# A change to a kernel

A Trainium2 kernel in raw Bass. Each change is traced through the code before it is run; then its result is given, and at the end why.

## The inputs

The reference program's inputs, by name, type and shape:

~~~text
x: float32 [6250, 256]
src: int32 [100000]
dst: int32 [100000]
L0_gnn_W: float32 [256, 256]
L0_gnn_att_src: float32 [8, 32]
L0_gnn_att_dst: float32 [8, 32]
L0_gnn_bias: float32 [256]
L0_mix_wq: float32 [256, 256]
L0_mix_bq: float32 [256]
L0_mix_wk: float32 [256, 256]
L0_mix_bk: float32 [256]
L0_mix_wv: float32 [256, 256]
L0_mix_bv: float32 [256]
L0_mix_wo: float32 [256, 256]
L0_mix_bo: float32 [256]
L0_ffn_Wr: float32 [256, 8]
L0_ffn_br: float32 [8]
L0_ffn_W1: float32 [8, 256, 512]
L0_ffn_b1: float32 [8, 512]
L0_ffn_W2: float32 [8, 512, 256]
L0_ffn_b2: float32 [8, 256]
L0_ffn_gamma: float32 [256]
L0_ffn_beta: float32 [256]
~~~

## The kernel

This version passes the check below. Parts that the changes do not touch are left out, as marked.

~~~python
from contextlib import ExitStack
import concourse.bass as bass
from concourse import mybir
F32 = mybir.dt.float32
I32 = mybir.dt.int32
BF16 = mybir.dt.bfloat16
ALU = mybir.AluOpType
ACT = mybir.ActivationFunctionType
AX_X = mybir.AxisListType.X
P = 128
N, D = 6250, 256
HEADS, FH = 8, 32
EDGES = 100000
# ... lines 14 to 22 left out
NT = -(-N // P)
# ... lines 24 to 27 left out
HW = D + 2 * HEADS
QUAD = 4
BODY = 4 * QUAD
ET = 784
EP = ET * P
STEPS = ET + NT - 1
BODIES = STEPS // BODY
SC = -(-STEPS // P)
SW = SC * P
WHOLE = EDGES // P
NB = NT - 1
CH = 112
CL = EP // CH
SUMS = (0, 1, 3, 4)
AD_AT = 448
# ... lines 43 to 48 stand in the diff
              gamma, beta, out, table, src_pad, dst_pad, asrc_tab, smax_tab, xn_d, xa_d, dst_rows, spread):
    with ExitStack() as ctx:
        def sb(name, shape, dt=F32):
            return ctx.enter_context(nc.sbuf_tensor(name, shape, dt))
        def sem(name):
            return ctx.enter_context(nc.semaphore(name))
        bank = [ctx.enter_context(nc.psum_tensor(f"bank{i}", [P, 512], F32)) for i in range(8)]
        xT = sb("xT", [P, C * NP])
        xTv = xT[:].rearrange("p (c n) -> p c n", c=C)
        acc = sb("acc", [P, NT * ROW])
        accx = acc[:, 0:NT * D].rearrange("p (n f) -> p n f", f=D)
        accv = acc[:].rearrange("p (n f) -> p n f", f=ROW)
        aa = sb("aa", [P, NT * 24])
        aav = aa[:].rearrange("p (n k) -> p n k", k=24)
        mr = sb("mr", [P, NT * 2])
        mrv = mr[:].rearrange("p (n k) -> p n k", k=2)
        ident = sb("ident", [P, P])
        iota_f = sb("iota_f", [P, P])
        ones = sb("ones", [P, P])
        zeros = sb("zeros", [P, D])
        headmask = sb("headmask", [P, P])
# ... lines 70 to 76 stand in the diff
        bet = sb("bet", [P, D])
        wrs = sb("wrs", [P, C, EXPERTS])
        brow_aa = sb("brow_aa", [1, SW], I32)
        brow_acc = sb("brow_acc", [1, SW], I32)
        dl = sb("dl", [P, SW])
        srci = sb("srci", [P, SW], I32)
        idx = sb("idx", [P, BODY], I32)
        kb = sb("kb", [P, C, HEADS])
        m_sb = sb("m_sb", [P, C, D])
# ... lines 86 to 92 stand in the diff
        def area(size, parts=P, ints=False):
            a = at[0]
            at[0] += size
# ... lines 96 to 102 stand in the diff
        pad_i = area(2 * (EP - EDGES), 1, True).rearrange("p (k e) -> p k e", k=2)
        rows_i = area(2 * SW, ints=True).rearrange("p (k c e) -> p k c e", k=2, c=SC)
        rows_f = area(2 * SW).rearrange("p (k c e) -> p k c e", k=2, c=SC)
        dlb = area(SW // 2).bitcast(BF16).rearrange("p (c e) -> p c e", c=SC)
        stats = area(48).rearrange("p (t k) -> p t k", k=6)
        mv = [area(16).rearrange("p (t k) -> p t k", k=2) for _ in range(2)]
        rstd = [area(8) for _ in range(2)]
        attb = area(2 * D).rearrange("p (k f) -> p k f", k=2)
        xs = [area(D) for _ in range(2)]
# ... lines 112 to 118 stand in the diff
        oh = [area(QUAD * P).rearrange("p (t d) -> p t d", t=QUAD) for _ in range(4)]
        oht = [area(QUAD * P).rearrange("p (t e) -> p t e", t=QUAD) for _ in range(2)]
        away = [area(QUAD * P).rearrange("p (t d) -> p t d", t=QUAD) for _ in range(2)]
        dlr = area(BODY * P // 2).bitcast(BF16).rearrange("p (t e) -> p t e", t=BODY)
        et, el = area(QUAD * HEADS).rearrange("p (t k) -> p t k", t=QUAD), area(QUAD * HEADS).rearrange("p (t k) -> p t k", t=QUAD)
        eu = [area(QUAD * HEADS).rearrange("p (t k) -> p t k", t=QUAD) for _ in range(2)]
        ev = area(QUAD * HEADS).rearrange("p (t k) -> p t k", t=QUAD)
        kxs = area(2 * D).rearrange("p (c n) -> p c n", c=C)
        ea, eb, ph, qn = area(2 * D), area(2 * D), area(2 * D), area(2 * D)
        xg = area(2 * D).rearrange("p (t f) -> p t f", f=D)
        xr, xo = area(2 * D).rearrange("p (t f) -> p t f", f=D), area(2 * D).rearrange("p (t f) -> p t f", f=D)
        rq, rq2, rqx = area(16), area(16), area(2 * D)
        kvg, ksum = area(C * D).rearrange("p (m f) -> p m f", m=C), area(C)
        gT, kvm, ksr = area(C * D), area(C * P).rearrange("p (m f) -> p m f", m=C), area(D, 1)
        at[0] = 0
        ys = [area(2 * D).rearrange("p (t f) -> p t f", f=D) for _ in range(2)]
        xa = [area(2 * D).rearrange("p (t f) -> p t f", f=D) for _ in range(2)]
        st2 = area(12).rearrange("p (t k) -> p t k", k=6)
        ab2 = [area(4).rearrange("p (t k) -> p t k", k=2) for _ in range(2)]
        mv2 = [area(4).rearrange("p (t k) -> p t k", k=2) for _ in range(2)]
# ... lines 139 to 146 left out
        zt, ot = ([area(D) for _ in range(2)] for _ in range(2))
        yb = [dl[:, D * k:D * k + D] for k in range(2)]
        st3, mv3 = area(6), area(2)
        const, ld, pads, padded, wts, w_att = (sem(n) for n in ("const", "ld", "pads", "padded", "weights", "w_att"))
        setup_dve, setup_pe, rows_got, watt = (sem(n) for n in ("setup_dve", "setup_pe", "rows_got", "watt"))
        x_in, x_rest = [sem(f"x_in{i}") for i in range(2)], sem("x_rest")
        rstd_made, rstd2_made, rstd3_made = (sem(n) for n in ("rstd_made", "rstd2_made", "rstd3_made"))
        stat, xs_made, xn_made, xs_turned, xts_out, xts_kept = (sem(n) for n in ("stat", "xs_made", "xn_made", "xs_turned", "xts_out", "xts_kept"))
        h_made, ht_out, aa_kept, gen_zero = (sem(n) for n in ("h_made", "ht_out", "aa_kept", "gen_zero"))
        xn_stored = [sem(f"xn_stored{i}") for i in range(2)]
        stored = [sem(f"table_stored{i}") for i in range(2)]
        rows_turned, srci_made, shift_dve, shift_pe, sm_ready, shift_ready = (sem(n) for n in ("rows_turned", "srci_made", "shift_dve", "shift_pe", "sm_ready", "shift_ready"))
# ... lines 159 to 165 stand in the diff
        added = [sem(f"added{t}") for t in range(QUAD)]
        et_made, el_made, away_made, dlr_used, ksum_added, dlb_made, dst_rows_out = (
            sem(n) for n in ("et_made", "el_made", "away_made", "dlr_used", "ksum_added", "dlb_made", "dst_rows_out"))
        dlr_in = [sem(f"dlr_in{j}") for j in range(4)]
        got = [sem(f"gathered{i}") for i in range(BODY)]
        xg_in, kx_out, k_made, k_out, phi_made, g_made = (sem(n) for n in ("xg_in", "kx_out", "k_made", "k_out", "phi_made", "g_made"))
        m_dve, m_pe = sem("m_dve"), sem("m_pe")
        xr_in, q_made, q_out, phiq_made, norm_made, norm_dve, rq_made, rqx_made, rq_spread, qn_made, att_made, xo_made, xo_stored, xo_free = (
            sem(n) for n in ("xr_in", "q_made", "q_out", "phiq_made", "norm_made", "norm_dve", "rq_made", "rqx_made",
                             "rq_spread", "qn_made", "att_made", "xo_made", "xo_stored", "xo_free"))
        den_done, x1_dve, x1_scaled, ab_made, x1_made, y_made, y_turned, y_out, y_used = (sem(n) for n in ("den_done", "x1_dve", "x1_scaled", "ab_made", "x1_made", "y_made", "y_turned", "y_out", "y_used"))
        xa_in = [sem(f"xa_in{i}") for i in range(2)]
        route_dve, route_pe, route_act, picked, w1_in, w2_in, w2_scaled = (
            sem(n) for n in ("route_dve", "route_pe", "route_act", "picked", "w1_in", "w2_in", "w2_scaled"))
        hid_made, hid_out, moe_made, yb_made, yb_full, z_made, z_dve, zn_made, zg_made, out_made = (
            sem(n) for n in ("hid_made", "hid_out", "moe_made", "yb_made", "yb_full", "z_made", "z_dve", "zn_made", "zg_made", "out_made"))
        out_stored = [sem(f"out_stored{i}") for i in range(2)]
# ... lines 183 to 195 left out
        def exact_maxima_pool(pool):
            dst_flat, src_flat = dst_pad.rearrange("t e -> (t e)"), src_pad.rearrange("t e -> (t e)")
            pool.wait_ge(zeroed, 7)
# ... lines 199 to 207 left out
            pool.sem_inc(gen_pool, 1)
# ... lines 209 to 219 left out
            pool.sem_inc(gen_pool, 1)
# ... lines 221 to 240 left out
        def exact_maxima_dve(dve, linker):
# ... lines 242 to 251 left out
            then(dve.tensor_copy(ends[:, 1, :], f_dst[:, CL - 1:CL].broadcast_to([CH, HEADS])))
            dve.tensor_copy(ends[:, 2, :], f_dst[:, 0:1].broadcast_to([CH, HEADS]))
# ... lines 254 to 277 left out
        settled = sem("settled")
        def settle(eng):
            eng.sem_inc(settled, 1)
        def blocks_of(engine, starts, width, k, n):
            return nc.values_load_multi_w_load_instructions(
                starts[0:1, bass.ds(k, n)], engines=[engine], min_val=0, max_val=NB * width,
                skip_runtime_bounds_check_because="a block is the sum of NB comparisons, times width")[1]
        def rows_of(t, i, n=1):
            return t[bass.ds(i * P, n * P), :].rearrange("(n p) f -> p n f", p=P)
        @block.sync
        def _(sp):
            with nc.allow_non_contiguous_dma(reason="the last destination of each edge tile"):
                sp.dma_start(ld_i, dst[0:WHOLE * P].rearrange("(t e) -> e t", e=P)[P - 1:P, :]).then_inc(ld, 16)
            for k in range(2):
                sp.dma_start(accx[:, 8 * k:8 * k + 8, :], rows_of(x, 8 * k, 8)).then_inc(x_in[k], 16)
            for k, (a, b) in enumerate(((src, src_pad), (dst, dst_pad))):
                flat = b.rearrange("t e -> (t e)")
                sp.dma_start(flat[0:EDGES].rearrange("(a b) -> a b", a=32), a.rearrange("(a b) -> a b", a=32)).then_inc(padded, 16)
                if k == 0:
                    sp.wait_ge(pads, 2)
# ... lines 298 to 305 stand in the diff
                sp.dma_start(t[:], w.rearrange("(a f) -> a f", a=1).broadcast_to([P, D])).then_inc(out_stored[k], 16)
            for k, w in enumerate((g_as, g_ad)):
                sp.dma_start(attb[:, k, :], w.rearrange("(a h) f -> a (h f)", a=1).broadcast_to([P, D])).then_inc(stored[k], 16)
            sp.dma_start(accx[:, 16:NT - 1, :], rows_of(x, 16, NT - 17)).then_inc(x_rest, 16)
            sp.wait_ge(const, CONSTS)
            sp.dma_start(accx[0:LAST, NT - 1, :], x[(NT - 1) * P:N, :]).then_inc(x_rest, 16)
            def store(u, h):
                g = 2 * u + h
                sp.wait_ge(ht_out, 8 * (g + 1) + 2)
                sp.dma_start(rows_of(table, 8 * g, 8), ht[:, 8 * h:8 * h + 8, 0:ROW]).then_inc(stored[h], 16)
                sp.wait_ge(xn_made, 8 * (g + 1))
                sp.wait_ge(xn_stored[h], 16 * u + 16)
                sp.dma_start(rows_of(xn_d, 8 * g, 8), accx[:, bass.ds(8 * g, 8), :]).then_inc(xn_stored[h], 16)
            for h in range(2):
                sp.sem_inc(xn_stored[h], 16)
# ... lines 321 to 324 left out
            sp.dma_start(table[(NT - 1) * P:NP, :], ht[:, 0, 0:ROW]).then_inc(stored[0], 16)
# ... lines 326 to 338 left out
            def att(r, w=2):
                sp.wait_ge(xo_made, r + 1)
                if w == 2:
                    sp.dma_start(xr, rows_of(x, 2 * r, 2)).then_inc(xr_in, 16)
                else:
                    sp.dma_start(xr[0:LAST, 0, :], x[(NT - 1) * P:N, :]).then_inc(xr_in, 16)
                sp.wait_ge(xo_made, r + 2)
                if w == 2:
                    sp.dma_start(rows_of(xa_d, 2 * r, 2), xo).then_inc(xo_stored, 16)
                else:
                    sp.dma_start(xa_d[(NT - 1) * P:NP, :], xo[:, 0, :]).then_inc(xo_stored, 16)
                sp.wait_ge(xo_stored, 16 * (r + 1))
                sp.sem_inc(xo_free, 1)
# ... lines 352 to 354 left out
            with sp.Fori(0, PAIRS) as r:
                att(r)
            att(PAIRS, 1)
# ... lines 358 to 369 left out
            for e in range(TOPK):
# ... lines 371 to 375 left out
                sp.dma_start(b2s[:, e, :], b2[pick, :].broadcast_to([P, D])).then_inc(w2_in, 16)
# ... lines 377 to 385 left out
        def _(pool):
            n = [0]
            def link(ins):
                n[0] += 1
                ins.then_inc(const, 1)
                pool.wait_ge(const, n[0])
            pool.memset(pad_i[:, 0, :], 0).then_inc(pads, 1)
            pool.memset(pad_i[:, 1, :], PAD_DST).then_inc(pads, 1)
            link(pool.memset(ones[:], 1.0))
            pool.memset(half[:], -0.5)
            link(pool.memset(zeros[:], 0.0))
            link(pool.memset(ident[:], 0.0))
            link(pool.affine_select(out=ident[:], in_=ident[:], compare_op=ALU.not_equal, fill=1.0, base=0,
                                    pattern=[[-1, P]], channel_multiplier=1))
            link(pool.iota(place[:], [[0, 1]], base=0, channel_multiplier=1, allow_small_or_imprecise_dtypes=True))
            link(pool.iota(bnum, [[0, 1]], base=1, channel_multiplier=1, allow_small_or_imprecise_dtypes=True))
            link(pool.iota(bthr, [[0, 1]], base=P, channel_multiplier=P, allow_small_or_imprecise_dtypes=True))
            link(pool.iota(stepk, [[1, SW]], base=0, channel_multiplier=0, allow_small_or_imprecise_dtypes=True))
            link(pool.iota(kcol, [[P, SC]], base=0, channel_multiplier=1, allow_small_or_imprecise_dtypes=True))
            link(pool.iota(iota_f[:], [[1, P]], base=0, channel_multiplier=0, allow_small_or_imprecise_dtypes=True))
            link(pool.memset(headmask[:], 0.0))
            for k in range(P // FH):
                last = pool.memset(headmask[FH * k:FH * k + FH, FH * k:FH * k + FH], 1.0)
            link(last)
            link(pool.memset(kbmask[:], 0.0))
# ... lines 411 to 413 left out
            link(last)
            link(pool.memset(accx[:, NT - 1, :], 0.0))
            assert n[0] == CONSTS, n[0]
            def deviation(g, h, width=8):
                pool.wait_ge(stat, 3 * g + 3)
                pool.tensor_tensor(rstd[h][:, 0:width], mv[h][:, 0:width, 1], half[:, 0:width], ALU.pow).then_inc(rstd_made, 1)
            for k, t in enumerate((dst_pad, src_pad)):
                deviation(k, k)
                if k == 0:
                    pool.wait_ge(setup_dve, 8)
                    pool.wait_ge(padded, 64)
                for c in range(SC):
# ... lines 426 to 432 stand in the diff
            def zero(u, h):
                pool.wait_ge(xn_stored[h], 16 * u + 32)
                g = 2 * u + h
                pool.memset(accx[:, 8 * g:8 * g + 8, :], 0.0).then_inc(zeroed, 1)
            pool.sem_inc(aa_kept, 16)
            with pool.Fori(0, 2) as u:
                for h in range(2):
                    for j in range(8):
                        keep(16 * u + 8 * h + j, 8 * h + j)
                    deviation(2 * u + 2 + h, h)
            for j in range(8):
                keep(32 + j, j)
# ... lines 445 to 455 left out
            pool.memset(acc[:, (NT - 1) * D:], 0.0).then_inc(zeroed, 1)
# ... lines 457 to 460 left out
            pool.sem_inc(sm_ready, 1)
# ... lines 462 to 471 left out
            with pool.Fori(0, BODIES) as i:
                gathers(i)
            pool.sem_inc(x1_made, 2)
# ... lines 475 to 507 left out
            pool.sem_inc(out_made, 2)
# ... lines 509 to 513 left out
        def _(act):
            act.sem_inc(xts_out, 2)
            act.sem_inc(xts_kept, 2)
            act.sem_inc(ht_out, 2)
# ... lines 518 to 523 left out
            def h_out(i, j, q, u, first):
# ... lines 525 to 528 left out
                act.copy(ht[:, j, :], bank[2 + q][:, 0:HW]).then_inc(ht_out, 1)
# ... lines 530 to 549 left out
            def load_dlr(q, j):
                act.wait_ge(dlr_used, q + 1)
                act.dma_start(dlr[:, QUAD * (j % 4):QUAD * (j % 4) + QUAD, :],
                              dst_rows[bass.ds(QUAD * q, QUAD), :].rearrange("(a t) e -> a t e", a=1).broadcast_to([P, QUAD, P])).then_inc(dlr_in[j % 4], 16)
# ... lines 554 to 558 left out
            def one_hots(q, j, u):
# ... lines 560 to 564 left out
                act.activation(oh[j % 4], away[1], ACT.Relu, bias=ones[:, 0:1], scale=-1.0).then_inc(oh_made, 1)
                act.wait_ge(dlr_used, q + 1 + 4)
                act.wait_ge(ad_made, q + 1)
                act.activation(oht[j % 2], away[0], ACT.Relu, bias=ones[:, 0:1], scale=-1.0).then_inc(oht_made, 1)
# ... lines 569 to 576 left out
            def kv_h0(r, w=2):
                n = w * P
                act.wait_ge(k_made, r + 1)
                act.copy(kxs[:, :, 0:n], xTv[:, :, bass.ds(2 * P * r, n)]).then_inc(kx_out, 1)
            def kv_h1(r, w=2):
                act.wait_ge(k_made, r + 2)
                act.wait_ge(phi_made, r + 1)
                act.activation(ea[:, 0:w * D], bank[5][:, 0:w * D], ACT.Exp)
                act.activation(eb[:, 0:w * D], bank[5][:, 0:w * D], ACT.Relu).then_inc(k_out, 1)
            def att_h0(r, w=2):
                n = w * P
                act.wait_ge(q_made, r + 1)
                act.wait_ge(phiq_made, r + 1)
                for m in range(C):
                    sl = slice(m * 2 * P, m * 2 * P + n)
                    act.activation(ea[:, sl], bank[5][:, sl], ACT.Exp, bias=bqs[:, m:m + 1])
                    last = act.activation(eb[:, sl], bank[5][:, sl], ACT.Relu, bias=bqs[:, m:m + 1])
                last.then_inc(q_out, 1)
            def att_h1(r, w=2):
                act.wait_ge(rq_made, r + 1)
                act.wait_ge(rq_spread, r + 1)
                act.copy(rqx[:, 0:w * D].rearrange("p (k f) -> p k f", f=FH),
                         rq[:, 0:w * HEADS].unsqueeze(2).broadcast_to([P, w * HEADS, FH])).then_inc(rqx_made, 1)
            def body(i, early, late, left=2):
                for j in range(4):
                    q = 4 * i + j
                    if j in early:
                        early[j]()
                    if left:
                        one_hot_far(q + 4)
                    if left or j < 2:
                        p_of(q + 2, j + 2)
                    if left:
                        stage(q + 2, j + 2)
                        one_hots(q + 4, j, i + 1)
                        if left > 1:
                            load_dlr(q + 8, j)
                    if j in late:
                        late[j]()
            act.sem_inc(dlr_used, 4)
            act.sem_inc(p_made, 2)
            act.sem_inc(oht_made, 1)
            act.sem_inc(oh_made, 1)
            act.sem_inc(k_out, 1)
            act.sem_inc(q_out, 1)
            act.wait_ge(dst_rows_out, 16)
            for q in range(4):
                load_dlr(q, q)
            for q in range(4):
                one_hot_far(q)
                one_hots(q, q, 0)
                load_dlr(q + 4, q)
                if q >= 2:
                    p_of(q - 2, q - 2)
# ... lines 631 to 643 stand in the diff
                act.copy(xTv[:, :, bass.ds(2 * P * r, w * P)],
                         bank[q][:].rearrange("p (c n) -> p c n", c=C)[:, :, 0:w * P]).then_inc(y_out, 1)
            def normalize(r, q, w=2):
                act.wait_ge(ab_made, 3 * r + 3 + 3)
                act.wait_ge(y_used, r + 1)
                for t in range(w):
                    x1 = accv[:, bass.ds(2 * r + t, 1), 0:D].rearrange("p a f -> p (a f)")
                    last = act.activation(ys[q][:, t, :], x1, ACT.Identity, bias=ab2[q][:, t, 1:2], scale=ab2[q][:, t, 0:1])
                last.then_inc(y_made, 1)
            act.sem_inc(y_out, 2)
            act.sem_inc(y_made, 2)
            normalize(0, 0)
# ... lines 656 to 672 left out
            act.sem_inc(hid_out, 4)
# ... lines 674 to 677 left out
        def _(pe):
            pe.wait_ge(const, CONSTS)
            pe.wait_ge(setup_dve, 1)
            cut = (0, 400, WHOLE)
            for k in range(2):
                last = pe.matmul(bank[k][0:NB, 0:cut[k + 1] - cut[k]], ones[0:1, 0:NB], ld_f[0:1, cut[k]:cut[k + 1]], start=True, stop=True)
            last.then_inc(setup_pe, 1)
            pe.wait_ge(setup_dve, 5)
            for k in range(2):
                pe.matmul(bank[2 + k][0:1, 0:SW // 2], ones[0:NB, 0:1], moved[:, k * SW // 2:(k + 1) * SW // 2], start=True, stop=True)
            for c in range(SC):
                last = pe.matmul(bank[4][:, c:c + 1], moved[:, c * P:c * P + P], ones[0:NB, 0:1], start=True, stop=True)
            last.then_inc(setup_pe, 1)
            pe.sem_inc(xs_turned, 2)
            pe.sem_inc(h_made, 4)
# ... lines 693 to 700 left out
            def project(i, q, k):
                pe.wait_ge(xts_out, i + 1 + 2)
                pe.wait_ge(ht_out, i + 1)
                for c in range(C):
                    last = pe.matmul(bank[2 + q][:, 0:HW], xts[k][:, c, :], wg[:, c, :], start=(c == 0), stop=(c == C - 1))
# ... lines 706 to 723 left out
            for k in (1, 0):
                for c in range(SC):
                    b = 2 * k + c // 4
                    last = pe.transpose(bank[b][:, c % 4 * P:c % 4 * P + P], rows_f[:, k, c, :], ident[:])
                last.then_inc(rows_turned, 1)
            pe.wait_ge(shift_dve, 2)
            pe.transpose(bank[4][0:16, 0:P], ext, ident[:]).then_inc(shift_pe, 1)
            pe.wait_ge(shift_dve, 4)
            pe.matmul(bank[4][:, 128:144], ones[0:16, :], exd, start=True, stop=True).then_inc(shift_pe, 1)
            pe.wait_ge(shift_dve, 8)
            general = pe.value_load(flag[0:1, 0:1], min_val=0, max_val=1)
            with pe.If(general):
                exact_maxima_pe(pe)
# ... lines 737 to 742 stand in the diff
            def spread_ad(q, j, b):
                pe.wait_ge(oht_made, q + 1 + 1)
                if not (isinstance(q, int) and q < 2):
                    pe.wait_ge(eu_made, q - 1)
                for t in range(QUAD):
                    o = AD_AT + 16 * t
                    last = pe.matmul(bank[2 if j % 2 == 0 else 7][:, o:o + 16], oht[j % 2][:, t, :], aa[:, 8:][:, bass.ds(b[t], 16)], start=True, stop=True)
                last.then_inc(ad_made, 1)
            def sum_up(q, j):
                pe.wait_ge(oh_made, q + 1 + 1)
                pe.wait_ge(weighed, q + 1)
                for t in range(QUAD):
                    pe.wait_ge(added[t], q + 4 if t < QUAD - 1 else q + 5)
                    last = pe.matmul(bank[SUMS[t]][:, 0:ROW], oh[j % 4][:, t, :], gath[:, 4 * (j % 4) + t, :], start=True, stop=True)
                last.then_inc(summed, 1)
            def kv_h0(r, ts, w=2):
                pe.wait_ge(kx_out, r + 1)
                pe.wait_ge(k_out, r + 1)
# ... lines 761 to 767 stand in the diff
                    last.then_inc(k_made, 1)
            def kv_h2(r, w=2):
                k = P if w == 2 else LAST
                pe.wait_ge(phi_made, r + 2)
                pe.wait_ge(xg_in, 16 * r + 16)
                for m in range(C):
                    for t in range(w):
                        pe.matmul(bank[6][:, m * D:m * D + D], ph[0:k, t * D + m * P:t * D + m * P + P], xg[0:k, t, :],
                                  start=False, stop=(w == 1 and m == C - 1))
                for m in range(C):
                    for t in range(w):
                        last = pe.matmul(bank[5][:, m:m + 1], ph[0:k, t * D + m * P:t * D + m * P + P], ones[0:k, 0:1],
                                         start=(t == 0), stop=(t == w - 1))
                last.then_inc(g_made, 1)
            def m_stage():
# ... lines 783 to 790 left out
                for m in range(C):
                    o = bank[5][:, m * P:m * P + P]
                    pe.matmul(o, bvs[0:1, m * P:m * P + P], ksr[0:1, m * P:m * P + P], start=True, stop=False)
# ... lines 794 to 801 left out
            def att_h0(r, w=2):
                n = w * P
                pe.wait_ge(q_out, r + 1)
                if not (isinstance(r, int) and r == 0):
                    pe.wait_ge(xo_made, r)
                for m in range(C):
                    for c in range(C):
                        last = pe.matmul(bank[5][:, m * 2 * P:m * 2 * P + n], wqs[:, c, m * P:m * P + P], xTv[:, c, bass.ds(2 * P * r, n)],
                                         start=(c == 0), stop=(c == C - 1))
                last.then_inc(q_made, 1)
            def att_h1(r, w=2):
                pe.wait_ge(phiq_made, r + 2)
                for t in range(w):
                    for m in range(C):
                        last = pe.matmul(bank[5][:, 8 * t:8 * t + 8], ph[:, m * 2 * P + t * P:m * 2 * P + t * P + P], kb[:, m, :],
                                         start=(m == 0), stop=(m == C - 1))
                last.then_inc(norm_made, 1)
            def att_h2(r, w=2):
                pe.wait_ge(rqx_made, r + 1)
                pe.wait_ge(qn_made, r + 1)
                for m in range(C):
                    for t in range(w):
                        last = pe.transpose(bank[6][:, m * 2 * P + t * P:m * 2 * P + t * P + P], rqx[:, t * D + m * P:t * D + m * P + P], ident[:])
                last.then_inc(rq_spread, 1)
            def att_h3(r, rqs, w=2):
                pe.wait_ge(qn_made, r + 2)
                pe.wait_ge(rq_made, rqs)
# ... lines 829 to 835 stand in the diff
            def body(i, hooks, last=False):
                b = blocks_of(mybir.EngineType.PE, brow_aa, 24, BODY * i + 3 * QUAD, QUAD if last else BODY)
                for j in range(4):
                    q = 4 * i + j
                    if not (last and j >= 1):
                        spread_ad(q + 3, j + 3, b[QUAD * j:QUAD * j + QUAD])
                    if not (last and j == 3):
                        sum_up(q + 1, j + 1)
                    if j in hooks:
                        hooks[j]()
            b = blocks_of(mybir.EngineType.PE, brow_aa, 24, 0, 3 * QUAD)
            for q in range(3):
                spread_ad(q, q, b[QUAD * q:QUAD * q + QUAD])
            sum_up(0, 0)
            def ks(r, w=2):
                return {2 + t: lambda t=t: kv_h0(r, (t,), w) for t in range(w)}
            body(0, ks(0))
            with pe.Fori(1, PAIRS) as i:
                body(i, {**ks(i), 1: lambda: kv_h2(i - 1)})
            body(PAIRS, {**ks(PAIRS, 1), 1: lambda: kv_h2(PAIRS - 1)})
# ... lines 856 to 868 stand in the diff
            def turn_y(r, q, w=2):
                pe.wait_ge(y_made, r + 1 + 2)
                pe.wait_ge(y_out, r + 1)
                for c in range(C):
                    for t in range(w):
                        last = pe.transpose(bank[q][:, c * D + t * P:c * D + t * P + P], ys[q][:, t, c * P:c * P + P], ident[:])
                last.then_inc(y_turned, 1)
                k = P if w == 2 else LAST
                for t in range(w):
                    last = pe.matmul(bank[2][0:1, 0:D], ones[0:k, 0:1], ys[q][0:k, t, :], start=False, stop=(w == 1))
                last.then_inc(y_used, 1)
            with pe.Fori(0, PAIRS // 2) as u:
# ... lines 881 to 884 left out
            for c in range(C):
                last = pe.matmul(bank[3][:, c:c + 1], mrow[0:1, c * P:c * P + P], ones[0:1, 0:1], start=True, stop=True)
# ... lines 887 to 892 left out
            pe.matmul(bank[3][:, 32:36], ones[0:1, :], sel, start=True, stop=True).then_inc(route_pe, 1)
# ... lines 894 to 917 left out
        def _(dve):
# ... lines 919 to 952 left out
            dve.wait_ge(const, CONSTS)
            dve.wait_ge(setup_pe, 1)
            cut = (0, 400, WHOLE)
            for k in range(2):
                last = dve.tensor_scalar(before[:, cut[k]:cut[k + 1]], bank[k][0:NB, 0:cut[k + 1] - cut[k]], bthr, None, ALU.is_lt)
            then(last)
            then(dve.tensor_reduce(cnt, before, AX_X, ALU.add))
            then(dve.tensor_add(key, cnt, bnum))
            then(dve.tensor_scalar(moved, stepk, key, None, ALU.is_ge))
            dve.wait_ge(setup_pe, 2)
            for k in range(2):
                for t, width in ((brow_aa, 24), (brow_acc, ROW)):
                    dve.tensor_scalar(t[0:1, k * SW // 2:(k + 1) * SW // 2], bank[2 + k][0:1, 0:SW // 2], float(width), None, ALU.mult)
            then(dve.tensor_copy(bcol, bank[4][:, 0:SC]))
# ... lines 967 to 969 left out
            dve.wait_ge(wts, 16 * WEIGHTS)
            for k in range(2):
                dve.wait_ge(stored[k], 16)
                last = dve.tensor_mul(prod[:, k, :, :], wg[:, :, 0:D], attb[:, k:k + 1, :].broadcast_to([P, C, D]))
# ... lines 974 to 988 left out
            dve.wait_ge(rows_got, 16 * 2 * SC)
            dve.tensor_copy(rows_f[:, 0, :, :], rows_i[:, 0, :, :])
            for c in range(SC):
# ... lines 992 to 995 left out
            for k, t in ((1, dl), (0, srci)):
                dve.wait_ge(rows_turned, 2 - k)
                dve.tensor_copy(t[:, 0:512], bank[2 * k][:])
                last = dve.tensor_copy(t[:, 512:SW], bank[2 * k + 1][:, 0:SW - 512])
# ... lines 1000 to 1011 left out
            dve.tensor_copy(sm, exb[:, 0:8].unsqueeze(1).broadcast_to([P, NT, HEADS]))
# ... lines 1013 to 1015 left out
            dve.wait_ge(zeroed, 7)
# ... lines 1017 to 1025 left out
            dve.memset(ksum, 0.0).then_inc(ksum_zero, 1)
            dve.wait_ge(ksum_zero, 1)
            for t in range(QUAD):
                dve.sem_inc(added[t], 4 if t < QUAD - 1 else 5)
            dve.sem_inc(et_made, 2)
            dve.sem_inc(el_made, 2)
            dve.sem_inc(ksum_added, 2)
            for t in (phi_made, phiq_made, qn_made, xo_made, xo_free):
                dve.sem_inc(t, 1)
            def weigh(q, j):
# ... lines 1036 to 1038 left out
                dve.tensor_mul(h, h, g[:, :, D:ROW].unsqueeze(3).broadcast_to([P, QUAD, HEADS, FH])).then_inc(weighed, 1)
# ... lines 1040 to 1066 left out
            def kv_h1(r, w=2):
                dve.wait_ge(k_out, r + 2)
                dve.wait_ge(g_made, r + 1)
                dve.scalar_tensor_tensor(out=ph[:, 0:w * D], in0=ea[:, 0:w * D], scalar=1.0, in1=eb[:, 0:w * D],
                                         op0=ALU.min, op1=ALU.add).then_inc(phi_made, 1)
            def kv_h2(r):
                dve.wait_ge(g_made, r + 2)
                dve.wait_ge(ksum_added, r + 2)
                dve.tensor_add(ksum, ksum, bank[5][:, 0:C]).then_inc(ksum_added, 1)
            def m_stage():
# ... lines 1077 to 1086 left out
                then(dve.tensor_mul(kvm, bank[5][:, 0:D].rearrange("p (m f) -> p m f", m=C), headmask[:].unsqueeze(1).broadcast_to([P, C, P])))
                dve.wait_ge(m_pe, 3)
                then(dve.tensor_copy(m_sb[:], bank[6][:].rearrange("p (m f) -> p m f", m=C)))
            def att_h1(r, w=2):
                n = w * P
                dve.wait_ge(q_out, r + 2)
                dve.wait_ge(qn_made, r + 1)
                dve.scalar_tensor_tensor(out=halves(ph, n), in0=halves(ea, n), scalar=1.0, in1=halves(eb, n),
                                         op0=ALU.min, op1=ALU.add).then_inc(phiq_made, 1)
            def att_h2(r, w=2):
                dve.wait_ge(norm_made, r + 1)
                then = linker(norm_dve, r)
                then(dve.tensor_scalar(rq2[:, 0:8 * w], bank[5][:, 0:8 * w], NORM_EPS, None, ALU.add))
                dve.reciprocal(rq[:, 0:8 * w], rq2[:, 0:8 * w]).then_inc(rq_made, 1)
            def att_h3(r, w=2):
                n = w * P
                dve.wait_ge(rq_spread, r + 2)
                dve.wait_ge(att_made, r + 1)
                dve.tensor_mul(halves(qn, n), halves(ph, n), halves(bank[6], n)).then_inc(qn_made, 1)
            def att_h4(r, w=2):
                dve.wait_ge(att_made, r + 2)
                dve.wait_ge(xr_in, 16 * r + 16)
                dve.wait_ge(xo_free, r + 1)
                dve.tensor_add(xo[:, 0:w, :], bank[5][:, 0:w * D].rearrange("p (t f) -> p t f", f=D), xr[:, 0:w, :]).then_inc(xo_made, 1)
            def body(i, hooks, last=False):
                b = blocks_of(mybir.EngineType.DVE, brow_acc, ROW, BODY * i, BODY)
                for j in range(4):
                    q = 4 * i + j
                    more = not (last and j >= 2)
                    score_and_add(q + 2 if more else None, j + 2, i + (j + 2) // 4, q, b[QUAD * j:QUAD * j + QUAD])
                    if j in hooks:
                        hooks[j]()
                    if more:
                        weigh(q + 2, j + 2)
            for q in range(2):
                score_and_add(q, q, 0, None, None)
# ... lines 1123 to 1142 stand in the diff
            then(dve.tensor_scalar(den, den, 1e-30, None, ALU.max))
            then(dve.reciprocal(den, den))
            def scale(r, w=2):
                t1 = accv[:, bass.ds(2 * r, w), :]
                h = t1[:, :, 0:D].rearrange("p t (k f) -> p t k f", f=FH)
                dve.tensor_mul(h, h, t1[:, :, D:ROW].unsqueeze(3).broadcast_to([P, w, HEADS, FH])).then_inc(x1_scaled, 1)
            def statistics2(r, q, w=2):
                then = linker(x1_dve, 3 * r)
                dve.wait_ge(x1_made, r + 1 + 2)
                settle(dve)
                for t in range(w):
                    last = dve.bn_stats(st2[:, t, :], accv[:, bass.ds(2 * r + t, 1), 0:D].rearrange("p a f -> p (a f)"))
                then(last)
# ... lines 1156 to 1169 left out
            dve.sem_inc(ab_made, 3)
# ... lines 1171 to 1202 left out
            then(dve.tensor_add(rt[:, 0:8], bank[3][0:1, 16:24], brs[:]))
# ... lines 1204 to 1227 left out
            dve.sem_inc(z_made, 2)
# ... lines 1229 to 1251 left out
_SCRATCH = [("table", (NP, ROW), F32), ("src_pad", (ET, P), I32), ("dst_pad", (ET, P), I32), ("asrc_tab", (NP, HEADS), F32),
            ("smax_tab", (NP, HEADS), F32), ("xn_d", (NP, D), F32), ("xa_d", (NP, D), F32), ("dst_rows", (SW, P), BF16)]
# ... lines 1254 to 1270 left out
~~~

## The check

Each version is built for the chip and then run in the instruction-level simulator with its race detector on. The run must end, and the outputs must be finite and agree with the reference within bounds. A version can fail by a data race, a semaphore race, a deadlock, NaN or inf, wrong values, a read of memory that it has not written, or a refusal by the build. The simulator fills memory that was never written with NaN and refuses most reads of bytes that still belong to an earlier tile.

## Change 1, to the kernel above

~~~diff
--- before.py
+++ after.py
@@ -43,6 +43,7 @@
 PAIRS = NT // 2
 FJ = HIDDEN // P
 EJ = TOPK * FJ
+THIRD = 65
 PAD_DST = NP - 1
 assert STEPS == BODIES * BODY and NT % 16 == 1 and BODIES >= 2 * PAIRS + 4 and CL % 16 == 0
 def gps_layer(nc, x, src, dst, gW, g_as, g_ad, g_bias, wq, bq, wk, bk, wv, bv, wo, bo, Wr, br, W1, b1, W2, b2,
@@ -70,7 +71,9 @@
         kbmask = sb("kbmask", [P, C, HEADS])
         wg = sb("wg", [P, C, HW])
         wqs, wks, wvs, wos = (sb(n, [P, C, D]) for n in ("wqs", "wks", "wvs", "wos"))
-        bks, bvs, bos, gbs, bsum = (sb(n, [1, D]) for n in ("bks", "bvs", "bos", "gbs", "bsum"))
+        bvs = sb("bvs", [1, D])
+        bk_parts, bsum_parts = (sb(n, [THIRD, D], BF16) for n in ("bk_parts", "bsum_parts"))
+        part_ones = sb("part_ones", [THIRD, P], BF16)
         brs = sb("brs", [1, EXPERTS])
         bqs = sb("bqs", [P, C])
         gam = sb("gam", [P, D])
@@ -86,7 +89,7 @@
         half = sb("half", [P, 8])
         place = sb("place", [P, 1])
         flag = sb("flag", [1, 1], I32)
-        WORK = 17072
+        WORK = 15760
         work = sb("work", [P, WORK])
         worki = work[:].bitcast(I32)
         at = [0]
@@ -96,7 +99,9 @@
             assert at[0] <= WORK, at[0]
             return (worki if ints else work)[0:parts, a:a + size]
         ld_i, ld_f = area(WHOLE, 1, True), area(WHOLE, 1)
-        before, stepk, moved = area(WHOLE, NB), area(SW, NB), area(SW, NB)
+        ht = area(16 * HW).rearrange("p (t f) -> p t f", f=HW)
+        htf = ht.rearrange("p t f -> p (t f)")[0:NB, :]
+        before, stepk, moved = htf[:, 0:WHOLE], htf[:, WHOLE:WHOLE + SW], htf[:, WHOLE + SW:WHOLE + 2 * SW]
         kcol, bcol, tcol, tcol_i = area(SC), area(SC), area(SC), area(SC, ints=True)
         b128 = area(SC)
         bthr, bnum, cnt, key = area(1, NB), area(1, NB), area(1, NB), area(1, NB)
@@ -112,7 +117,8 @@
         xts = [area(D).rearrange("p (c n) -> p c n", c=C) for _ in range(4)]
         prod = area(2 * C * D).rearrange("p (k c f) -> p k c f", k=2, c=C)
         ext, exb, exm, exr, exd = area(16), area(16), area(8), area(1, 16), area(16, 16)
-        ht = area(16 * HW).rearrange("p (t f) -> p t f", f=HW)
+        bks, bos, gbs, bsum, rest = (area(D, THIRD) for _ in range(5))
+        part = area(D // 2, THIRD).bitcast(BF16)
         sm = area(NT * HEADS).rearrange("p (n k) -> p n k", k=HEADS)
         at[0] = 0
         gath = area(BODY * ROW).rearrange("p (t f) -> p t f", f=ROW)
@@ -159,7 +165,7 @@
         gen_dve, gen_pe, gen_pool, gen_dma, gen_copy, gen_copy2, gen_got, gen_put, gen_scan, gen_done = (
             sem(n) for n in ("gen_dve", "gen_pe", "gen_pool", "gen_dma", "gen_copy", "gen_copy2", "gen_got", "gen_put",
                              "gen_scan", "gen_done"))
-        zeroed, ksum_zero = sem("zeroed"), sem("ksum_zero")
+        zeroed, ksum_zero, parts_made = sem("zeroed"), sem("ksum_zero"), sem("parts_made")
         idx_staged, oh_made, oht_made, ad_made, eu_made, eu_pos, p_made, weighed, summed = (
             sem(n) for n in ("idx_staged", "oh_made", "oht_made", "ad_made", "eu_made", "eu_pos", "p_made",
                              "weighed", "summed"))
@@ -298,8 +304,10 @@
                 sp.dma_start(flat[EDGES:EP].rearrange("(a b) -> a b", a=1), pad_i[:, k, :]).then_inc(padded, 16)
             for t, w in ((wg[:, :, 0:D], gW), (wks[:], wk), (wqs[:], wq), (wvs[:], wv), (wos[:], wo), (wrs[:], Wr)):
                 sp.dma_start(t, w.rearrange("(c p) f -> p c f", p=P)).then_inc(wts, 16)
-            for t, w in ((bks, bk), (bvs, bv), (bos, bo), (gbs, g_bias), (brs, br)):
+            for t, w in ((bvs, bv), (brs, br)):
                 sp.dma_start(t[:], w.rearrange("(a f) -> a f", a=1)).then_inc(wts, 16)
+            for t, w in ((bks, bk), (bos, bo), (gbs, g_bias)):
+                sp.dma_start(t, w.rearrange("(a f) -> a f", a=1).broadcast_to([THIRD, D])).then_inc(wts, 16)
             with nc.allow_non_contiguous_dma(reason="256 numbers"):
                 sp.dma_start(bqs[:], bq.rearrange("(c p) -> p c", p=P)).then_inc(wts, 16)
             for k, (t, w) in enumerate(((gam, gamma), (bet, beta))):
@@ -426,7 +434,19 @@
                     pool.indirect_dma_start(out=rows_i[:, 1 - k, c, :], out_offset=None, in_=t[:, :],
                                             in_offset=bass.IndirectOffsetOnAxis(ap=tcol_i[:, c:c + 1], axis=0)).then_inc(rows_got, 16)
             pool.wait_ge(wts, 16 * WEIGHTS)
-            pool.tensor_add(bsum[:], bos[:], gbs[:]).then_inc(const, 1)
+            link(pool.tensor_add(bsum, bos, gbs))
+            pool.memset(part_ones[:], 1.0)
+            pool.memset(bk_parts[:], 0.0)
+            link(pool.memset(bsum_parts[:], 0.0))
+            for b, parts in ((bks, bk_parts), (bsum, bsum_parts)):
+                left = b
+                for row in (0, 32, 64):
+                    link(pool.tensor_copy(part, left))
+                    link(pool.tensor_copy(parts[row:row + 1, :], part[row:row + 1, :]))
+                    if row < 64:
+                        link(pool.tensor_sub(rest, left, part))
+                        left = rest
+            pool.sem_inc(parts_made, 1)
             def keep(i, j):
                 pool.wait_ge(ht_out, i + 1 + 2)
                 pool.tensor_copy(aav[:, bass.ds(i, 1), 0:16], ht[:, j:j + 1, D:HW]).then_inc(aa_kept, 1)
@@ -631,13 +651,13 @@
                     stage(q - 2, q - 2)
             body(0, {2: lambda: kv_h0(0)}, {})
             with act.Fori(1, PAIRS) as i:
-                body(i, {0: lambda: kv_h1(i - 1), 2: lambda: kv_h0(i)}, {})
-            body(PAIRS, {0: lambda: kv_h1(PAIRS - 1), 2: lambda: kv_h0(PAIRS, 1)}, {})
-            body(PAIRS + 1, {0: lambda: kv_h1(PAIRS, 1)}, {})
+                body(i, {2: lambda: kv_h0(i)}, {0: lambda: kv_h1(i - 1)})
+            body(PAIRS, {2: lambda: kv_h0(PAIRS, 1)}, {0: lambda: kv_h1(PAIRS - 1)})
+            body(PAIRS + 1, {}, {0: lambda: kv_h1(PAIRS, 1)})
             A = PAIRS + 2
             with act.Fori(0, PAIRS) as r:
-                body(A + r, {0: lambda: att_h0(r)}, {1: lambda: att_h1(r)})
-            body(A + PAIRS, {0: lambda: att_h0(PAIRS, 1)}, {1: lambda: att_h1(PAIRS, 1)}, left=1)
+                body(A + r, {}, {0: lambda: att_h0(r), 2: lambda: att_h1(r)})
+            body(A + PAIRS, {}, {0: lambda: att_h0(PAIRS, 1), 2: lambda: att_h1(PAIRS, 1)}, left=1)
             body(BODIES - 1, {}, {}, left=0)
             def y_evac(r, q, w=2):
                 act.wait_ge(y_turned, r + 1)
@@ -737,6 +757,7 @@
             pe.wait_ge(shift_ready, 1)
             pe.sem_inc(summed, 4)
             pe.sem_inc(ad_made, 2)
+            pe.wait_ge(parts_made, 1)
             pe.matmul(bank[6][:], zeros[:, 0:P], zeros[:].unsqueeze(1).broadcast_to([P, C, D]), start=True, stop=False)
             for t in (k_made, g_made, rq_spread, att_made):
                 pe.sem_inc(t, 1)
@@ -761,7 +782,7 @@
                 pe.wait_ge(ksum_added, r + 2)
                 for t in ts:
                     o = bank[5][:, t * D:t * D + D]
-                    pe.matmul(o, ones[0:1, :], bks[0:1, :], start=True, stop=False)
+                    pe.matmul(o, part_ones[:], bk_parts[:], start=True, stop=False)
                     for c in range(C):
                         last = pe.matmul(o, kxs[:, c, t * P:t * P + P], wks[:, c, :], start=False, stop=(c == C - 1))
                 if ts[-1] == w - 1:
@@ -829,7 +850,7 @@
                 pe.wait_ge(xo_made, r + 1)
                 for t in range(w):
                     o = bank[5][:, t * D:t * D + D]
-                    pe.matmul(o, ones[0:1, :], bsum[0:1, :], start=True, stop=False)
+                    pe.matmul(o, part_ones[:], bsum_parts[:], start=True, stop=False)
                     for m in range(C):
                         last = pe.matmul(o, qn[:, m * 2 * P + t * P:m * 2 * P + t * P + P], m_sb[:, m, :], start=False, stop=(m == C - 1))
                 last.then_inc(att_made, 1)
@@ -856,13 +877,13 @@
             body(PAIRS + 1, {1: lambda: kv_h2(PAIRS, 1), 2: m_stage, 3: lambda: att_h0(0)})
             A = PAIRS + 2
             def att(r, w=2, w_next=2):
-                return {0: lambda: att_h1(r, w), 1: lambda: att_h3(r - 1, r + 1), 2: lambda: att_h2(r, w), 3: lambda: att_h0(r + 1, w_next)}
-            body(A, {**att(0), 1: lambda: None})
+                return {0: lambda: att_h2(r - 1), 1: lambda: att_h1(r, w), 2: lambda: att_h3(r - 1, r + 1), 3: lambda: att_h0(r + 1, w_next)}
+            body(A, {1: lambda: att_h1(0), 3: lambda: att_h0(1)})
             with pe.Fori(1, PAIRS - 1) as r:
                 body(A + r, att(r))
             body(A + PAIRS - 1, att(PAIRS - 1, 2, 1))
             body(A + PAIRS, {**att(PAIRS, 1), 3: lambda: None})
-            body(BODIES - 1, {1: lambda: att_h3(PAIRS, PAIRS + 1, 1)}, last=True)
+            body(BODIES - 1, {0: lambda: att_h2(PAIRS, 1), 2: lambda: att_h3(PAIRS, PAIRS + 1, 1)}, last=True)
             pe.wait_ge(added[QUAD - 1], STEPS // QUAD + 5)
             pe.matmul(bank[2][0:1, 0:D], zeros[:, 0:1], zeros[:, 0:D], start=True, stop=False)
             pe.sem_inc(y_used, 2)
@@ -1123,20 +1144,23 @@
                 weigh(q, q)
             body(0, {})
             with dve.Fori(1, PAIRS) as i:
-                body(i, {0: lambda: kv_h1(i - 1), 2: lambda: kv_h2(i - 1)})
-            body(PAIRS, {0: lambda: kv_h1(PAIRS - 1), 2: lambda: kv_h2(PAIRS - 1)})
+                body(i, {1: lambda: kv_h1(i - 1), 2: lambda: kv_h2(i - 1)})
+            body(PAIRS, {1: lambda: kv_h1(PAIRS - 1), 2: lambda: kv_h2(PAIRS - 1)})
             def end_of_kv():
                 kv_h2(PAIRS)
                 m_stage()
-            body(PAIRS + 1, {0: lambda: kv_h1(PAIRS, 1), 2: end_of_kv})
+            body(PAIRS + 1, {1: lambda: kv_h1(PAIRS, 1), 2: end_of_kv})
             A = PAIRS + 2
             def att(r, w=2):
-                return {0: lambda: att_h1(r, w), 1: lambda: att_h2(r, w), 2: lambda: att_h4(r - 1), 3: lambda: att_h3(r, w)}
-            body(A, {**att(0), 2: lambda: None})
+                def phi():
+                    att_h3(r - 1)
+                    att_h1(r, w)
+                return {1: phi, 2: lambda: att_h2(r, w), 3: lambda: att_h4(r - 1)}
+            body(A, {1: lambda: att_h1(0), 2: lambda: att_h2(0)})
             with dve.Fori(1, PAIRS) as r:
                 body(A + r, att(r))
             body(A + PAIRS, att(PAIRS, 1))
-            body(BODIES - 1, {2: lambda: att_h4(PAIRS, 1)}, last=True)
+            body(BODIES - 1, {1: lambda: att_h3(PAIRS, 1), 3: lambda: att_h4(PAIRS, 1)}, last=True)
             dve.wait_ge(added[QUAD - 1], STEPS // QUAD + 5)
             then = linker(den_done)
             den = accv[:, :, D:ROW]
~~~

### Trace

1. Hunks in order.
 - `THIRD = 65`.
 - `bks, bos, gbs, bsum` become work-area views; `bk_parts`, `bsum_parts`, `part_ones` are new BF16 tensors.
 - `WORK` goes from 17072 to 15760.
 - `ht` moves forward and aliases `before, stepk, moved`; `rest` and `part` are new.
 - Semaphore `parts_made` is new.
 - SP loads three biases as broadcasts to 65 partitions.
 - Pool splits each bias into three BF16 parts.
 - ACT hooks move from early to late.
 - PE waits `parts_made`; its two bias matmuls use BF16.
 - PE and DVE attention hooks shift, and DVE `kv_h1` moves to j=1.

2. Does the space assert hold? NT=49, STEPS=832, SC=7, SW=896, C=2. Old phase one: 1562+2573+28+7+4+704+1792+1792+448+48+32+16+512+512+1024+1024+72+4352+392 = 16894 words. New: 16894-2573+5*256+128 = 15729, under 15760. For phase two, `g[:, :, D:ROW]` spans HEADS columns, so ROW=264: `gath` 4224, `oh` to 6272, `oht` 7296, `away` 8320, `dlr` 9344, `et/el/eu/ev` 9504, `kxs` 10016, `ea..qn` 12064, `xg` 12576, `xr/xo` 13600, `rq..rqx` 14144, `kvg/ksum` 14658, the rest 15682. It fits. Phase three has eight lines left out. Fixed tensors fall by 5120 bytes and gain 2304, and work falls by 5248 bytes, so the SBUF total shrinks.

3. Can ACT fill `ht` while `moved` is still read? The aliases need 781+1792=2573 of 4352 words. DVE finishes `moved` before setup_dve 5; PE reads it, then runs `project` later on the same queue. Matmuls complete in program order, and `act.copy(ht...)` reads the bank that `project` made. The `h_out` wait is among the lines left out, but that copy needs the projection anyway. The alias is ordered through PE.

4. What does `ht` now overlap later? It lies at 1562-5914, over `gath` (0-4224) and `oh` (4224-6272). Readers are Pool `keep` and the SP stores. A gather needs the finished table, though its wait is not printed. `oh` buffers 0 to 3 start at 4224, 4736, 5248 and 5760, over the second half of `ht` (3738-5914). The last second-half store must land before ACT writes them. ACT's `one_hots` waits are left out, as are the SP lines after the stores. PE raises `summed` by 4 only after `shift_ready`, which would fit such a wait, but no printed line shows `stored` reaching it. This stays open.

5. `rows_f` moves to 8449-10241, over `dlr` (8320-9344). Could `dlr` be loaded before PE transposes `rows_f[:,0]`? ACT waits `dst_rows_out, 16`; the preceding ACT lines are left out. In the earlier layout `dlr` touched only the tail of `rows_f[:,1]`. This too stays open and is not evidence of a fault.

6. New bias areas: `bks` starts at 13929, so `gbs` is 14441-14697 and `ksum` at 14656 lies inside it. Does DVE's `memset(ksum)` race with the bias load or Pool's read? DVE first waits `zeroed, 7`; Pool's zeroing follows its `wait_ge(wts...)` and all linked bias operations. The overlap is ordered.

7. Parts arithmetic: `part` rounds `left` to BF16 three times, into rows 0, 32, 64, all legal starts, with `rest = left - part` in fp32 after the first two. The source row equals the destination row, and all 65 rows hold the bias. Other rows are zero by memset, and ones are exact in BF16, so the product is the sum of three parts in fp32 PSUM with K=65. Every dependent Pool step has `link`; PE waits `parts_made`. `bk_parts`'s memset precedes a linked memset and touches the same partition's core as its later row copy. Weight DMA count: five single loads become two plus three, so `WEIGHTS` is unchanged. The `n[0] == CONSTS` assert precedes the extra links.

8. KV for i=1: ACT `kv_h1(0)` waits k_made 1 and phi_made 1, and makes k_out 2. DVE j=1 waits k_out 2, g_made 1, makes phi_made 2; PE j=1 `kv_h2(0)` waits phi_made 2; DVE j=2 adds `ksum`, which PE `kv_h0(1)` awaits with ksum_added 3. No printed wait points back. Middle and last trips keep these offsets.

9. Attention in body A: PE `att_h1(0)` writes norms to bank 5, DVE `att_h2(0)` reads them at j=2, and PE `att_h0(1)` overwrites bank 5 at j=3. The removed `att_h2(0)` wait on `rqx_made` used to order this, and `xo_made >= 1` is already met. What now? Before the j=3 hook, `sum_up(4A+4)` waits weighed 4A+5. DVE issues `weigh(4A+4)` at j=2 after `att_h2(0)`, and its queue is strict FIFO. The overwrite is ordered.

10. Middle trip r:
 - PE j=0 `att_h2(r-1)` waits rqx_made r and qn_made r.
 - DVE j=1 `att_h3(r-1)` waits rq_spread r+1 and att_made r, making qn_made r+1.
 - `att_h1(r)` waits q_out r+2 and that qn_made, so `ph` is free.
 - PE `att_h1(r)` then waits phiq_made r+2.
 - DVE `att_h2(r)` makes rq_made r+1, the count PE `att_h3(r-1, r+1)` needs before bank 5 is reused.
 - DVE `att_h4(r-1)` makes xo_made r+1, which PE `att_h0(r+1)` waits for.
 `rq` was read by ACT before rqx_made r, hence before rq_spread r+1. ACT's `att_h0(r)` waits phiq_made r+1 before rewriting `ea`.

11. Deadlock check within i: act late 0 needs only `q_made` from the preceding body. PE j=1 runs `spread_ad(4i+4)` and `sum_up(4i+2)` before its hook, so DVE's printed work up to j=1 does not need that hook. ACT late 2 waits on DVE j=2, whose hook precedes `weigh(4i+4)`. No printed cycle appears. At the end, body 50 runs `att_h3(PAIRS-1)` and `att_h1(PAIRS,1)`; body 51 runs PE `att_h2(PAIRS,1)` at 0 and `att_h3` at 2, with DVE at 1 and 3. Widths match: PAIRS-1 keeps w=2, PAIRS uses 1.

12. Weighing: no printed line yields a fault. The riskiest printed access is bank 5 in body A, closed by `pe.wait_ge(weighed, q + 1)`. What could still fail is a data race from moving `ht` under `oh`, or `rows_f` under `dlr`, whose waits are left out. The forecast is a pass.

Verdict before the run: it passes the check (chance of passing: 67 in 100).

### Result

The version failed with a data race.

~~~text
RaceCondition: Serialization hazard (Pool instruction with Q7 core 2 reading SBUF partitions 32-47 then Pool instruction with Q7 core 0 reading SBUF partitions 32-47): the earlier instruction completes at semaphore $108 >= 224 and engine Pool has only waited for $108 >= 0 when the current instruction issues; two Q7 cores both reading, or both writing, the same 16 SBUF partitions at the same time can corrupt data and hang the Pool engine (seen on trn2 hardware). Make the Pool engine wait for the earlier instruction's completion before it issues the current one.
Earlier instruction:
I-429 :  PL DMACopy out=[dt.int32@work_set+7425:[[15760, 128], [1, 128]]] in=[dt.int32@src_pad_set:[[128, 784], [1, 128]], dt.int32@work_set+5941:[[15760, 128], [1, 1]], R[Pool_last_index_427]] queue=qPoolDynamic mode=Copy oob_is_err=True cce_op=AluOpType.bypass single_packet=False ant_dge_precooked=False  update:S[rows_got]+=16
Current instruction:
I-445 :  PL TensorCopy wait:S[const]>=21 out=[dt.bfloat16@bk_parts_set+8192:[[256, 1], [1, 256]]] in=[dt.bfloat16@work_set+1039028:[[31520, 1], [1, 256]]]  update:S[const]++1
~~~

## Trying a fix

The earlier line, I-429, is the last gather: its offsets `tcol_i` start at partition 0, so core 2 reads partitions 32-47. Two tables times SC=7 gathers, each adding 16 to `rows_got`, complete at 224, and Pool waits for none. The current line, I-445, is the added `parts[row:row + 1, :]` copy at row 32: bf16 offset 1039028 over 31520 gives partition 32, and core 0 serves it because cores count from the operand's start. Its `const` wait, 21, covers compute only. The row 64 copies have the same slip against core 4. A repair can supply the full gather count before the first shifted row. One wait beside the `wts` wait covers rows 32 and 64 of both biases, while the gathers still issue together.

~~~diff
--- before.py
+++ after.py
@@ -435,4 +435,5 @@
                                             in_offset=bass.IndirectOffsetOnAxis(ap=tcol_i[:, c:c + 1], axis=0)).then_inc(rows_got, 16)
             pool.wait_ge(wts, 16 * WEIGHTS)
+            pool.wait_ge(rows_got, 16 * 2 * SC)
             link(pool.tensor_add(bsum, bos, gbs))
             pool.memset(part_ones[:], 1.0)
~~~

Pool now waits for 224 before any shifted row, the count DVE already awaits. All gathers are issued by then and depend on nothing later in Pool, so no deadlock is expected. Linked steps also cover the unlinked memsets before them, as with `headmask`. No space or count changes. The main risk is a hidden race where `ht` lies under `oh` or `rows_f` under `dlr`, since those waits are left out. Chance of passing: 73 in 100.

The patched version passed the check.

The run confirms that one wait on Pool passes the check, and the check reports no race in the layout that the try named as its main risk. The patched version was not run on a chip. The patch cures the fault. It stands a little earlier than needed: `bsum`'s addition, the three memsets, the row 0 copy into `bk_parts` and the `part` and `rest` steps before its row 32 copy give up their overlap with the gathers. No printed line needs another mend.

## Why change 1 failed

Two Pool instructions can have two different Q7 cores both reading, or both writing, the same 16 SBUF partitions at one time, unless Pool waits for the earlier one to complete before it issues the later. The rule comes from the message. Before the change the same gathers were awaited, in the printed lines, only by DVE, but the next printed Pool work, `pool.tensor_add(bsum[:], bos[:], gbs[:])`, starts at partition 0, so each core kept its own partitions. A chip can be harmed: the hazard is real on trn2, though whether this kernel would hit it was not run.

The trace in hindsight. Step 7 passed over the fault. It called rows 0, 32, 64 "all legal starts" and held that "Every dependent Pool step has `link`". It looked only for data dependencies among the new instructions, not at the gathers printed just before them. Step 12's "no printed line yields a fault" is therefore false: both instructions of the message are printed.

Step 7 also says the `bk_parts` memset uses "the same partition's core" as the row copy. For rows 32 and 64 that is false: cores 2 and 4 clear them, core 0 copies. What orders them is the `link` on the `bsum_parts` memset, since each core takes Pool instructions in order.

Step 2 counts the `ext` line as 72 words; `area(1, 16)` is one word on 16 partitions, so the line takes 57. The total is 15714, and `part` starts at 15194, as I-445 prints. In step 6 `bks` starts at 13914 and `gbs` spans 14426-14682; `ksum` at 14656 still lies inside. Step 8 gives the wait of ACT `kv_h1(0)` as k_made 1; the code has `act.wait_ge(k_made, r + 2)`, so it is 2, the count that PE `kv_h0(0)` makes, and the order still holds. Step 11 says that ACT's late hook 0 needs only `q_made`; `att_h0(r)` also waits `phiq_made, r + 1`, which DVE's `att_h1(r-1)` makes in the preceding body, so no cycle follows.

The suspicions left open in steps 4 and 5 concern a layout that the patched version keeps, so the check finds no fault there.

To carry over. When a Pool instruction follows Pool DMAs or computes whose operands start at other partitions, work out which Q7 core touches each group of 16 partitions. Where two different cores would both read, or both write, one group, check that Pool itself has waited for the earlier instruction to complete, even where no data passes between them. For a DMA that is the full count of its own semaphore; for a compute instruction, the semaphore of a later one that the same cores serve will also do.
